# A change to a kernel

A Trainium2 kernel in raw Bass. Each change is traced through the code before it is run; then its result is given, and at the end why.

## The inputs

The reference program's inputs, by name, type and shape:

~~~text
L0_attn_x: float32 [2, 1024, 128]
L0_attn_in_proj_w: float32 [512, 128]
L0_attn_conv_w: float32 [256, 1, 3]
L0_attn_conv_b: float32 [256]
L0_attn_x_proj_w: float32 [96, 256]
L0_attn_dt_proj_w: float32 [256, 64]
L0_attn_dt_proj_b: float32 [256]
L0_attn_D_param: float32 [256]
L0_attn_out_proj_w: float32 [128, 256]
L0_ffn_w_gate: float32 [352, 128]
L0_ffn_w_up: float32 [352, 128]
L0_ffn_w_down: float32 [128, 352]
L1_attn_W_kv_down: float32 [128, 128]
L1_attn_W_k_up: float32 [128, 128]
L1_attn_W_v_up: float32 [128, 128]
L1_attn_W_q: float32 [128, 128]
L1_attn_W_q_rope: float32 [128, 32]
L1_attn_W_k_rope: float32 [128, 32]
L1_attn_W_o: float32 [128, 128]
L1_ffn_w_up: float32 [512, 128]
L1_ffn_w_down: float32 [128, 512]
~~~

## The kernel

This version passes the check below. Parts that the changes do not touch are left out, as marked.

~~~python
import math
from contextlib import ExitStack
import concourse.bass as bass
from concourse import mybir
from concourse.alu_op_type import AluOpType as ALU
ACT = mybir.ActivationFunctionType
F32 = mybir.dt.float32
F16 = mybir.dt.float16
BF16 = mybir.dt.bfloat16
I32 = mybir.dt.int32
AX = mybir.AxisListType.X
P = 128
BANK = 512
# ... lines 14 to 17 left out
MASKED = -1e30
ROUND = 1.5 * 2.0 ** 22
EXPONENT = 0x7F800000
ROPE, HD, NH, GH = 32, 8, 16, 4
SCORE_BANKS, MAX_BANKS, VALUE_BANK, SIDE_BANKS = (0, 1), (2, 3, 4), 5, (6, 7)
def attention_pieces(tiles):
    half = tiles // 2
    out = []
    for lo in (0, half):
        for kt in range(lo + half):
            first = max(kt, lo)
            out.append((kt, first * P, (lo + half - first) * P, lo // half))
    return out
def score_units(pieces):
    return [(p, list(range(h, h + BANK // w)))
            for p, (_, _, w, _) in enumerate(pieces) for h in range(0, GH, BANK // w)]
def maximum_units(tiles):
    out = []
    half = tiles // 2
    for part in (0, 1):
        for qt in range(half * part, tiles):
# ... lines 39 to 41 left out
            out += [(qt, list(range(h, h + per)), first, keys, part) for h in range(0, GH, per)]
    return out
def front_steps(b, tiles, cts):
    C = (0, 1)
    out = [("stats", "A", b, c) for c in C]
    for c in C:
        out += [("norm", "A", b, c), ("turn", "A", b, c)]
# ... lines 49 to 55 left out
    if b == 0:
        out += [("fp4_quant", 0)]
    out += [("drive", b, ct) for ct in range(cts)]
    out += [("scan", b, ct) for ct in range(cts)]
    out += [("glu", b, ct) for ct in range(cts)]
    out += [("skip", b, ct) for ct in range(cts)]
    if b == 0:
        out += [("fp4_turn", 0), ("fp4_quant", 1)]
    out += [("mix", b, c) for c in C]
    out += [("stats", "B", b, c) for c in C]
    for c in C:
        out += [("norm", "B", b, c)] + [("qx", b, c, part) for part in range(QUANT_PARTS)] + [("turn", "B", b, c)]
        if (b, c) == (0, 0):
            out += [("fp4_turn", 1)]
        if (b, c) == (0, 1):
            out += [("fp4_quant", 2), ("fp4_turn", 2)]
    for j in range(tiles // 2 + 1):
        if j < tiles // 2:
            out += [("gu", b, 2 * j), ("gu", b, 2 * j + 1), ("qh", b, j, 0), ("qh", b, j, 1)]
        if j:
            out += [("hq", b, 2 * j - 2), ("hq", b, 2 * j - 1)]
        if j < tiles // 2:
            out += [("qh", b, j, 2), ("qh", b, j, 3)]
        if j:
            out += [("down", b, 2 * j - 2), ("down", b, 2 * j - 1)]
        if j < tiles // 2:
            out += [("qh", b, j, 4), ("qh", b, j, 5)]
    if b == 0:
        out += [("rope_weights",)]
    out += [("stats", "C", b, c) for c in C]
    for c in C:
        out += [("norm", "C", b, c), ("turn", "C", b, c)]
    for c in C:
        out += [("ckv", b, c), ("q", b, c), ("k", b, c), ("rope", b, c), ("rope_split", b, c), ("v", b, c)]
    return out
def ternary_steps(b, tiles):
    C = (0, 1)
    out = []
    if b == 0:
        out += [("ternary_alpha",)] + [("ternary_quant", k, part) for k in (0, 1) for part in (0, 1)]
    out += [("stats", "D", b, c) for c in C] + [("norm", "D", b, c) for c in C] + [("rms", b, c) for c in C]
    for c in C:
        out += [("rescale", b, c), ("turn", "D", b, c)]
    if b == 0:
        for c in C:
            out += [("up", b, n) for n in range(c * tiles // 2, (c + 1) * tiles // 2)] + [("gelu", b, c)]
            for n in range(c * tiles // 2, (c + 1) * tiles // 2 + 1):
                if n < (c + 1) * tiles // 2:
                    out += [("hidden", b, n)]
                if n > c * tiles // 2:
                    out += [("down2", b, n - 1)]
            out += [("finish", b, c)]
        return out
    for n in range(tiles + 2):
        if n < tiles:
            out += [("up", b, n)]
        if 1 <= n <= tiles:
            out += [("hidden", b, n - 1)]
        if n >= 2:
            out += [("down2", b, n - 2)]
            if (n - 1) % (tiles // 2) == 0:
                out += [("finish", b, (n - 2) // (tiles // 2))]
    return out
LENGTHS = dict(stats=12, norm=9, turn=8, xs=12, conv=23, z=20, logit=13, drive=12, scan=12, glu=12, skip=12, mix=10, qx=6, gu=10,
# ... lines 120 to 126 stand in the diff
    put, done = [], 0
    for s in steps:
        put.append((first + (end - first) * done / total, s))
        done += LENGTHS[s[0]]
    return put
def schedule(B, tiles, cts, groups, pieces, units, n_max):
    n = len(pieces)
    ends = [max(p for p in range(n) if pieces[p][3] == h) for h in (0, 1)]
    last = B * groups
    front = front_steps(0, tiles, cts)
    behind_mixer = front.index(("stats", "B", 0, 0))
    before, beside = front[:behind_mixer], front[behind_mixer:]
    second = front_steps(1, tiles, cts)
    cut = second.index(("stats", "B", 1, 0))
    both = spread(beside, 0, 1) + spread(second[:cut], *MIXER_SPAN)
    start = before + [v[1] for v in sorted(both, key=lambda v: v[0])]
# ... lines 143 to 149 stand in the diff
            mine = [u for u in range(len(units)) if units[u][0] == p]
# ... lines 151 to 160 stand in the diff
                put.append((lag, ("take", i, h)))
                if i * 2 + h < 2 * last - 1:
                    put.append((lag + 6 / size, ("ops", i, h)))
        for j in range(n_max):
            put.append((i - 1 + MAX_SPAN[0] + (MAX_SPAN[1] - MAX_SPAN[0]) * j / n_max, ("max", i, j)))
        put.append((i - 1 + MAX_SPAN[1] + ROWS_LAG, ("max_rows", i)))
    for b in range(B - 1):
        for part in (0, 1):
            put.append(((b + 1) * groups + 0.15 + 0.04 * part, ("attn_turn", b, part)))
            put.append(((b + 1) * groups + 0.18 + 0.04 * part, ("attn_out", b, part)))
    put.sort(key=lambda v: v[0])
    out = start + [v[1] for v in put]
    out.append(("ops", last - 1, 1))
    out += [(name, B - 1, part) for name in ("attn_turn", "attn_out") for part in (0, 1)]
    return out + ternary_steps(1, tiles)
def filled_banks(step):
    if step[0] == "gu":
        return [step + (0,), step + (1,)]
    if step[0] == "mixer_weights":
        return [step + (n,) for n in range(4)]
    if step[0] == "ternary_quant":
        return [step] if step[2] else []
    single = ("turn", "xs", "z", "logit", "mix", "hq", "down", "ckv", "q", "k", "rope", "v", "up", "hidden", "fp4_turn",
              "ternary_alpha", "attn_turn", "attn_out")
    return [step] if step[0] in single else []
def place_banks(steps, B):
    last = max(n for n, s in enumerate(steps) if s[0] == "weigh")
    first = min(n for n, s in enumerate(steps) if s[0] == "max")
    everything = tuple(range(8))
    bank, k = {}, 0
    for n, s in enumerate(steps):
        for u in filled_banks(s):
            ring = everything if n < first else SIDE_BANKS
            if n > last:
                ring = everything[:6]
            elif s[0] in ("up", "hidden") or (s[0] == "turn" and s[1] == "D"):
                ring = SIDE_BANKS[:1]
            bank[u] = ring[k % len(ring)]
            k += 1
    return bank
def two_layer_program(nc, x_in, in_proj_w, conv_w, conv_b, x_proj_w, dt_proj_w, dt_proj_b, D_param,
                      out_proj_w, w_gate, w_up4, w_down4, W_kv_down, W_k_up, W_v_up, W_q, W_q_rope,
                      W_k_rope, W_o, w_up, w_down, rotary, out):
    B, T, D = x_in.shape
    TB = T // P
# ... lines 206 to 208 left out
    R = dt_proj_w.shape[1]
    NI = w_gate.shape[0]
    F = w_up.shape[0]
    FT = F // P
    SCALE = 1.0 / math.sqrt(HD + ROPE)
    G = NH // GH
    KR = 3 * ROPE + 3 * HD
    SLOTS = 3
    VS = HD + 1
    PIECES = attention_pieces(TB)
    SCORES = score_units(PIECES)
    MAXIMA = maximum_units(TB)
    NP, NS, NM = len(PIECES), len(SCORES), len(MAXIMA)
    STEPS = schedule(B, TB, CT, G, PIECES, SCORES, NM)
    BANKS = place_banks(STEPS, B)
    KPARTS = [(k, min(P, NI - k)) for k in range(0, NI, P)]
    scores_until = lambda p: sum(u[0] <= p for u in SCORES)
    half_end = [max(p for p in range(NP) if PIECES[p][3] == h) for h in (0, 1)]
    assert T == 2 * BANK and D == P and len(KPARTS) == 3
    def seq(stage, c):
        return 2 * "ABCD".index(stage) + c
    def scaled_seq(stage, c):
        return 2 * "BD".index(stage) + c + 1
    def score_bank(i, u):
        ring = SCORE_BANKS + MAX_BANKS[2:] * (i == B * G - 1)
        return ring[(NS * i + u) % len(ring)]
    def slot_dmas(i):
        loads = [8 if g % G < SLOTS else 2 for g in range(i % SLOTS, i + 1, SLOTS)]
        return 16 * sum(loads)
    def down_bank(b, c):
        return SIDE_BANKS[1] if b == 0 else SIDE_BANKS[c]
    def norm_seq(stage, b, c):
        return 2 * b + c if stage == "B" else 2 * B + 2 * b + c
    with ExitStack() as ctx:
        def sb(name, shape, dt=F32):
            return ctx.enter_context(nc.sbuf_tensor(name, shape, dt))
        def sem(name):
            return ctx.enter_context(nc.semaphore(name))
        bank = [ctx.enter_context(nc.psum_tensor(f"bank{i}", [P, BANK], F32)) for i in range(8)]
        x = sb("x", [P, B * TB, D])
        xn = [sb(f"xn{b}", [P, TB, D]) for b in range(B)]
        xT = [sb(f"xT{b}", [P, T]) for b in range(B)]
# ... lines 251 to 256 stand in the diff
        onesmat = sb("onesmat", [P, P])
        half_neg = sb("half_neg", [P, TH])
        half_pos = sb("half_pos", [P, TH])
        probs = [sb(f"probs{i}", [P, GH, BANK]) for i in range(2)]
        raw = probs[0][:].rearrange("p h q -> p (h q)")
        in_raw = raw[:, 0:2 * E].rearrange("p (n d) -> p n d", d=D)
        out_raw = raw[:, 2 * E:3 * E]
        wgu_raw = raw[:, 3 * E:3 * E + 6 * D].rearrange("p (i n d) -> p i n d", i=2, d=D)
        wd_raw = raw[:, 3 * E + 6 * D:3 * E + 6 * D + NI]
        winT = sb("winT", [P, 2 * E])
        woutT = sb("woutT", [P, CT, D])
        cw = sb("cw", [P, CT, 3])
        cb = sb("cb", [P, CT])
        dpar = sb("dpar", [P, CT])
        dtb = sb("dtb", [P, CT])
        dtw = sb("dtw", [P, CT, R])
        xpw = sb("xpw", [R, E])
        meanw = sb("meanw", [R, 1])
        gbias = sb("gbias", [P, 1])
        vrep = sb("vrep", [P, CT, P])
        xs = sb("xs", [P, CT, T + 2])
        xc = sb("xc", [P, CT, T])
        sz = sb("sz", [P, CT, T])
        gate = sb("gate", [P, T])
        drive = sb("drive", [P, CT, T])
        wguT = sb("wguT", [P, 2, NI])
        wdT = sb("wdT", [P, 3, D])
        QN = 2 * NI
        qa = sb("qa", [P, QN])
        qm = sb("qm", [P, QN])
        qr = [sb(f"qr{i}", [P, QN]) for i in range(2)]
        bmax = sb("bmax", [P, QN // BLOCK])
        bscale = [sb(f"bscale{i}", [P, QN // BLOCK]) for i in range(2)]
        binv = sb("binv", [P, QN // BLOCK])
        sgate = [sb(f"sgate{i}", [P, NI]) for i in range(2)]
        hprod = [sb(f"hprod{i}", [P, 2, NI]) for i in range(2)]
        hqT = [sb(f"hqT{i}", [P, 3, P]) for i in range(2)]
        wq = sb("wq", [P, D])
        wkd = sb("wkd", [P, D])
        wku = sb("wku", [P, D])
        wvu = sb("wvu", [P, D])
        wo = sb("wo", [P, D])
        wrope = sb("wrope", [P, 2, 2, ROPE])
# ... lines 300 to 305 left out
        Qs = [sb(f"Qs{i}", [P, GH, T], F16) for i in range(SLOTS)]
        Ks = [sb(f"Ks{i}", [P, GH, T], F16) for i in range(SLOTS)]
        vaug = [sb(f"vaug{b}", [P, TB * NH * VS + 32]) for b in range(B)]
        mx = [sb(f"mx{i}", [P, GH, TB]) for i in range(2)]
        my = [sb(f"my{i}", [P, GH, TH]) for i in range(2)]
        negm = [sb(f"negm{i}", [GH * TB, P], F16) for i in range(2)]
        oT = [sb(f"oT{i}", [P, BANK]) for i in range(2)]
        rden = sb("rden", [P, TH, GH])
        wt_raw = [drive[:, 0, k * F:(k + 1) * F] for k in range(2)]
        tern, tneg = (drive[:, 1, k * F:(k + 1) * F] for k in range(2))
        wupT = sz[:, 1, 0:F]
        wdnT = sz[:, 1, F:2 * F].rearrange("p (n d) -> p n d", d=D)
        up_out = xc[:].rearrange("p n t -> p (n t)")[:, 0:TH * F]
        hg_half = xs[:].rearrange("p n t -> p (n t)")[:, 0:TH * F]
        hg = [hg_half[:, i * F:(i + 1) * F] for i in range(TH)]
        hT = [gate[:, i * F:(i + 1) * F].rearrange("p (n k) -> p n k", k=P) for i in range(2)]
        junk = sz[:, 0, 0:F]
        asum = sb("asum", [P, 2])
        thr = sb("thr", [P, 4])
        ssq = sb("ssq", [P, TB])
        rms = sb("rms", [P, TB])
        rinv = sb("rinv", [P, TB])
        ss2 = sb("ss2", [P, TB])
        rms2 = sb("rms2", [P, TB])
        rinv2 = sb("rinv2", [P, TB])
        bst = [[sb(f"bst{b}_{i}", [P, TH, 6]) for i in range(2)] for b in range(B)]
        mv = [[sb(f"mv{b}_{i}", [P, TH, 2]) for i in range(2)] for b in range(B)]
        veps = [[sb(f"veps{b}_{i}", [P, TH]) for i in range(2)] for b in range(B)]
        rstd = [[sb(f"rstd{b}_{i}", [P, TH]) for i in range(2)] for b in range(B)]
        scratch = nc.dram_tensor("split_scratch", (B, 2, NH, 3, HD, T), F16, kind="Internal").ap()
        x_dram = x_in.rearrange("b (n p) d -> p (b n) d", p=P)
        out_dram = out.rearrange("b (n p) d -> p (b n) d", p=P)
        n_load = {"x0": 1, "x1": 1, "x2": 1, "mixer": 8, "fp4": 5, "att": 8, "tern": 2}
        s_load = {n: sem("load_" + n) for n in n_load}
        s_ident, s_ones, s_pad = map(sem, ("ident", "ones", "pad"))
        s_stats, s_rstd, s_norm, s_xn, s_xnT, s_xT = (
            [sem(f"{name}{b}") for b in range(B)] for name in ("stats", "rstd", "norm", "xn", "xnT", "xT"))
        (s_wprep, s_wcopied, s_vrep, s_xs, s_raw, s_xc, s_z, s_tz, s_sz, s_logit, s_tgate, s_gates, s_drive, s_scan, s_glu, s_y, s_mix,
         s_x1) = map(sem, ("wprep", "wcopied", "vrep", "xs", "raw", "xc", "z", "tz", "sz", "logit", "tgate", "gates", "drive", "scan",
                           "glu", "y", "mix", "x1"))
        s_round = sem("round")
        (s_w4, s_w4T, s_w4c, s_gu, s_sg, s_hp, s_hq, s_hqT, s_hqc, s_dn, s_x2) = map(
            sem, ("w4", "w4T", "w4c", "gu", "sg", "hp", "hq", "hqT", "hqc", "dn", "x2"))
# ... lines 349 to 356 stand in the diff
        s_own = {e: sem("own_" + e) for e in ("dve", "act", "pool")}
        def linker(eng, name):
            n = [0]
            def count_own(ins):
                n[0] += 1
                ins.then_inc(s_own[name], 1)
                return n[0]
            def link(ins):
                eng.wait_ge(s_own[name], count_own(ins))
            return link, count_own
        def loaded(eng, name):
            eng.wait_ge(s_load[name], 16 * n_load[name])
        blocks = lambda v: v.rearrange("p (n k) -> p n k", k=BLOCK)
        spread_out = lambda v, n: v[:, 0:n // BLOCK, None].broadcast_to((P, n // BLOCK, BLOCK))
        def quantized(kind, *args):
            if kind == "w":
                n, = args
                v = wgu_raw[:, n].rearrange("p n d -> p (n d)") if n < 2 else wd_raw
                return v, 3 * D if n < 2 else NI, s_w4, n + 1
            if kind == "x":
                b, c = args
                return xn[b][:, c * TH:(c + 1) * TH, :].rearrange("p n d -> p (n d)"), TH * D, s_xn[b], scaled_seq("B", c)
            b, j = args
            J = b * TH + j
            return hprod[J % 2][:].rearrange("p n d -> p (n d)"), 2 * NI, s_hq, J + 1
        def run(parts):
            for name, *args in STEPS:
                if name in parts:
                    parts[name](*args)
        block = ctx.enter_context(nc.Block())
        @block.sync
        def _(sp):
            sp.dma_start(x[:, 0:TH, :], x_dram[:, 0:TH, :]).then_inc(s_load["x0"], 16)
            sp.dma_start(x[:, TH:TB, :], x_dram[:, TH:TB, :]).then_inc(s_load["x1"], 16)
            by_tile = lambda v: v.rearrange("(n p) -> p n", p=P)
            for dst, src in ((in_raw, in_proj_w.rearrange("(n p) d -> p n d", p=P)), (cw[:], conv_w.rearrange("(n p) a k -> p n (a k)", p=P)),
                             (cb[:], by_tile(conv_b)), (dpar[:], by_tile(D_param)), (dtb[:], by_tile(dt_proj_b)),
                             (dtw[:], dt_proj_w.rearrange("(n p) r -> p n r", p=P)), (xpw[:], x_proj_w[0:R, :]), (out_raw, out_proj_w)):
                sp.dma_start(dst, src, allow_slow_non_contiguous=True).then_inc(s_load["mixer"], 16)
            sp.wait_ge(s_pad, 1)
            for i, w in enumerate((w_gate, w_up4)):
                sp.dma_start(wgu_raw[:, i, 0:2, :], w[0:2 * P, :].rearrange("(n p) d -> p n d", p=P)).then_inc(s_load["fp4"], 16)
                sp.dma_start(wgu_raw[0:NI - 2 * P, i, 2, :], w[2 * P:NI, :]).then_inc(s_load["fp4"], 16)
# ... lines 400 to 409 left out
            def load_slot(i):
                b, g = divmod(i, G)
                s = i % SLOTS
                sp.wait_ge(s_rope, 2 * b + 2)
                if i >= SLOTS:
                    sp.wait_ge(s_sps, NS * (i - SLOTS + 1))
                if g < SLOTS:
                    for slot, rope, order in ((Qs[s], rsplit[b][0:ROPE], (0, 0, 1)), (Ks[s], rsplit[b][ROPE:2 * ROPE], (0, 1, 0))):
                        for k, n in enumerate(order):
                            sp.dma_start(slot[ROPE * k:ROPE * (k + 1), :, :], rope[:, n:n + 1, :].broadcast_to((ROPE, GH, T))).then_inc(s_slot[s], 16)
                sp.wait_ge(s_stored, 96 * (b + 1))
                for k, slot in enumerate((Qs[s], Ks[s])):
                    src = scratch[b, k].rearrange("h k d t -> (k d) h t")[:, GH * g:GH * g + GH, :]
                    sp.dma_start(slot[3 * ROPE:KR, :, :], src).then_inc(s_slot[s], 16)
            sp.wait_ge(s_ones, 1)
            for b in range(B):
                if b == 1:
                    sp.wait_ge(s_y, CT * B)
                    sp.dma_start(wt_raw[0].rearrange("p (n d) -> p n d", d=D), w_up.rearrange("(n p) d -> p n d", p=P)).then_inc(s_load["tern"], 16)
                    sp.dma_start(wt_raw[1], w_down).then_inc(s_load["tern"], 16)
                store_split(b)
                for g in range(G):
                    load_slot(G * b + g)
            for h in range(2 * B):
                sp.wait_ge(s_x4, h + 1)
                sp.dma_start(out_dram[:, h * TH:(h + 1) * TH, :], x[:, h * TH:(h + 1) * TH, :]).then_inc(s_out, 16)
            sp.wait_ge(s_out, 16 * 2 * B)
        @block.gpsimd
        def _(pool):
            link, _ = linker(pool, "pool")
            nc.gpsimd.memset(zerof[:], 0.0)
            link(nc.gpsimd.memset(zerob[:], 0.0))
            nc.gpsimd.affine_select(out=ident[:], in_=zerof[:], compare_op=ALU.not_equal, fill=1.0, base=0,
                                    pattern=[[-1, P]], channel_multiplier=1).then_inc(s_ident, 1)
            nc.gpsimd.memset(half_neg[:], -0.5)
            nc.gpsimd.memset(half_pos[:], 0.5)
            nc.gpsimd.memset(meanmat[:], 1.0 / E)
            nc.gpsimd.memset(onesmat[:], 1.0)
            nc.gpsimd.memset(xs[:, :, 0:1], 0.0)
            link(nc.gpsimd.memset(xs[:, :, T + 1:T + 2], 0.0))
            link(nc.gpsimd.memset(wgu_raw[64:P, :, 2, :], 0.0))
            pool.sem_inc(s_pad, 1)
            def rest_of_constants():
                nc.gpsimd.affine_select(out=identb[:], in_=zerob[:], compare_op=ALU.not_equal, fill=1.0, base=0,
# ... lines 454 to 459 stand in the diff
                    ins = nc.gpsimd.memset(vaug[b][:], 1.0)
                ins.then_inc(s_ones, 1)
            def stats(stage, b, c):
                n = seq(stage, c)
                pool.wait_ge(s_stats[b], n + 1)
                if n >= 2:
                    pool.wait_ge(s_norm[b], n - 1)
                link(nc.gpsimd.tensor_scalar(veps[b][n % 2][:], mv[b][n % 2][:, :, 1], LN_EPS, 0.0, ALU.add, ALU.add))
                nc.gpsimd.tensor_tensor(rstd[b][n % 2][:], veps[b][n % 2][:], half_neg[:], ALU.pow).then_inc(s_rstd[b], 1)
            def turn(stage, b, c):
                if (stage, b, c) == ("A", 0, 1):
                    rest_of_constants()
            def rms_of(b, c):
                n = 2 * b + c
                v = rms[:, c * TH:(c + 1) * TH]
                pool.wait_ge(s_ssq, n + 1)
                link(nc.gpsimd.tensor_tensor(v, ssq[:, c * TH:(c + 1) * TH], half_pos[:], ALU.pow))
                nc.gpsimd.tensor_scalar(v, v, 1.0 / math.sqrt(D), RMS_EPS, ALU.mult, ALU.add).then_inc(s_rms, 1)
            def finish(b, c):
                v = rms2[:, c * TH:(c + 1) * TH]
                pool.wait_ge(s_ss2, b * TB + (c + 1) * TH)
                link(nc.gpsimd.tensor_tensor(v, ss2[:, c * TH:(c + 1) * TH], half_pos[:], ALU.pow))
                nc.gpsimd.tensor_scalar(v, v, 1.0 / math.sqrt(F), RMS_EPS, ALU.mult, ALU.add).then_inc(s_rms2, 1)
            def glu(b, ct):
                if b == 0:
                    return
                pool.wait_ge(s_scan, CT * b + ct + 1)
                pool.wait_ge(s_sz, 4 * b + 2 * ct + 2)
                nc.gpsimd.tensor_tensor(drive[:, ct, :], drive[:, ct, :], sz[:, ct, :], ALU.mult).then_inc(s_glu, 1)
            n_round = [0]
            def quant_end(*what):
                src, n, done, _ = quantized(*what)
                k = n_round[0] % 2
                n_round[0] += 1
                pool.wait_ge(s_round, n_round[0])
                nc.gpsimd.tensor_tensor(blocks(src), blocks(qr[k][:, 0:n]), spread_out(bscale[k], n), ALU.mult).then_inc(done, 1)
            def fp4_quant(n):
                quant_end("w", n)
            def qx(b, c, part):
                if part == QUANT_PARTS - 1:
                    quant_end("x", b, c)
# ... lines 501 to 512 stand in the diff
                return slice(c * BANK, (c + 1) * BANK)
            def turn(stage, b, c):
                n = seq(stage, c)
                act.wait_ge(s_xnT[b], n + 1)
                nc.scalar.copy(xT[b][:, half(c)], bank[BANKS["turn", stage, b, c]][:]).then_inc(s_xT[b], 1)
            def mixer_weights():
                act.wait_ge(s_wprep, 1)
                nc.scalar.copy(winT[:, 0:E], bank[BANKS["mixer_weights", 0]][:, 0:E])
                nc.scalar.mul(winT[:, E:2 * E], bank[BANKS["mixer_weights", 0]][:, E:2 * E], 0.5).then_inc(s_wcopied, 1)
                act.wait_ge(s_wprep, 2)
                nc.scalar.copy(woutT[:], bank[BANKS["mixer_weights", 1]][:, 0:E].rearrange("p (n d) -> p n d", d=D)).then_inc(s_wcopied, 1)
                act.wait_ge(s_wprep, 3)
                src = bank[BANKS["mixer_weights", 2]]
                nc.scalar.copy(meanw[:], src[0:R, 0:1])
                nc.scalar.mul(gbias[:], src[:, 8:9], 0.5).then_inc(s_wcopied, 1)
            def xs_of(b, ct, c):
                src = bank[BANKS["xs", b, ct, c]]
                act.wait_ge(s_xs, 4 * b + 2 * ct + c + 1)
                if b:
                    act.wait_ge(s_xc, CT * b)
                    act.wait_ge(s_mix, 2 * b)
                nc.scalar.activation(xc[:, ct, half(c)], src[:], ACT.Identity, bias=cb[:, ct:ct + 1], scale=cw[:, ct, 1:2])
                nc.scalar.copy(xs[:, ct, 1 + c * BANK:1 + (c + 1) * BANK], src[:]).then_inc(s_raw, 1)
            def z_of(b, ct, c):
                act.wait_ge(s_z, 4 * b + 2 * ct + c + 1)
                if b:
                    act.wait_ge(s_glu, CT * b)
                src = bank[BANKS["z", b, ct, c]][:]
                if b:
                    nc.scalar.activation(sz[:, ct, half(c)], src, ACT.Tanh).then_inc(s_tz, 1)
                else:
                    nc.scalar.activation(sz[:, ct, half(c)], src, ACT.Silu, scale=2.0).then_inc(s_sz, 1)
            def logit(b, c):
                src = bank[BANKS["logit", b, c]]
                act.wait_ge(s_logit, 2 * b + c + 1)
                if b:
                    act.wait_ge(s_scan, CT * b)
                nc.scalar.activation(gate[:, half(c)], src[:], ACT.Tanh, bias=gbias[:], scale=0.5).then_inc(s_tgate, 1)
            def fp4_turn(n):
                src = bank[BANKS["fp4_turn", n]]
                act.wait_ge(s_w4T, n + 1)
                if n == 0:
# ... lines 555 to 596 left out
            def max_rows(i):
                act.wait_ge(s_mT, i + 1)
                if i >= 2:
                    act.wait_ge(s_mrow, 16 * (i - 1))
                nc.scalar.mul(negm[i % 2][:], bank[MAX_BANKS[0]][0:GH * TB, 0:P], -1.0).then_inc(s_negm, 1)
                act.wait_ge(s_negm, i + 1)
                act.wait_ge(s_slot[i % SLOTS], slot_dmas(i))
                act.dma_start(Qs[i % SLOTS][KR:KR + 1, :, :], negm[i % 2][:]).then_inc(s_mrow, 16)
            def score(i, u):
                p, heads = SCORES[u]
                n = NP * i + p
                w = PIECES[p][2]
                act.wait_ge(s_sps, NS * i + u + 1)
                if n >= 2:
                    act.wait_ge(s_pv, n - 1)
                h0, nh = heads[0], len(heads)
                src = bank[score_bank(i, u)][:, 0:nh * w].rearrange("p (h q) -> p h q", q=w)
                nc.scalar.activation(probs[n % 2][:, h0:h0 + nh, 0:w], src, ACT.Exp, scale=SCALE).then_inc(s_exp, 1)
            def take(i, h):
                act.wait_ge(s_pv, NP * i + half_end[h] + 1)
                if i >= 1:
                    act.wait_ge(s_ops, 2 * (i - 1) + h + 1)
                nc.scalar.copy(oT[h][:], bank[VALUE_BANK][:]).then_inc(s_oT, 1)
            def attn_turn(b, c):
                act.wait_ge(s_aTps, 2 * b + c + 1)
                nc.scalar.copy(xT[b][:, half(c)], bank[BANKS["attn_turn", b, c]][:]).then_inc(s_aT, 1)
# ... lines 623 to 632 left out
            def rms_of(b, c):
# ... lines 634 to 638 left out
                link(ins)
# ... lines 640 to 653 left out
            def square(b, t):
                i = b * TB + t
                act.wait_ge(s_gelu, i + 1)
                link(nc.scalar.activation(junk, hg[t % TH], ACT.Square, accum_out=ss2[:, t:t + 1]))
# ... lines 658 to 666 left out
            link, _ = linker(act, "act")
            run(dict(turn=turn, mixer_weights=mixer_weights, xs=xs_of, z=z_of, logit=logit, fp4_turn=fp4_turn, gu=gu, hq=hq,
                     ckv=ckv, q=high("q", s_qps, 0, s_qhi), k=high("k", s_kps, 2, s_khi), v=values, max_rows=max_rows,
                     score=score, take=take, attn_turn=attn_turn, ternary_alpha=ternary_alpha, ternary_quant=ternary_quant,
                     rms=rms_of, up=up, gelu=gelu, hidden=hidden))
        @block.vector
        def _(dve):
            link, count_own = linker(dve, "dve")
            xtiles = lambda b, c: x[:, b * TB + c * TH:b * TB + (c + 1) * TH, :]
            def stats(stage, b, c):
# ... lines 677 to 683 left out
                else:
                    dve.wait_ge(s_x3, 2 * b + c + 1)
                for t in range(TH):
                    ins = nc.vector.bn_stats(bst[b][n % 2][:, t, :], x[:, b * TB + c * TH + t, :])
                link(ins)
# ... lines 689 to 704 left out
            def conv(b, ct):
                dve.wait_ge(s_raw, 4 * b + 2 * ct + 2)
                link(nc.vector.scalar_tensor_tensor(out=xc[:, ct, :], in0=xs[:, ct, 0:T], scalar=cw[:, ct, 0:1],
# ... lines 708 to 718 left out
            def glu(b, ct):
# ... lines 720 to 736 left out
            def quant(part, *what):
                src, n, done, count = quantized(*what)
                if part == 0:
                    quant_ends.append((done, count))
# ... lines 741 to 747 left out
                if part == 0:
                    link(nc.vector.tensor_reduce(bmax[small], blocks(src), AX, ALU.max, apply_absolute_value=True))
                    link(nc.vector.tensor_scalar(scale[small], bmax[small], 1.0 / 6.0, 1e-12, ALU.mult, ALU.max))
# ... lines 751 to 753 left out
                elif part == 2:
                    link(nc.vector.tensor_scalar(qm[:, 0:n].bitcast(I32), qa[:, 0:n].bitcast(I32), EXPONENT, None, ALU.bitwise_and))
# ... lines 756 to 761 left out
                quant_count.append(count_own(ins))
            def fp4_quant(n):
# ... lines 764 to 768 left out
            def qx(b, c, part):
# ... lines 770 to 783 left out
            def gu(b, t):
# ... lines 785 to 787 left out
                if b:
                    link(nc.vector.scalar_tensor_tensor(out=sgate[i % 2][:], in0=sgate[i % 2][:], scalar=1.0,
# ... lines 790 to 793 left out
            def qh(b, j, part):
# ... lines 795 to 822 left out
            def rope_split(b, c):
                h = slice(c * BANK, (c + 1) * BANK)
                dve.wait_ge(s_rturn, 2 * b + c + 1)
                link(nc.vector.tensor_tensor(rsum[:], rsum[:], rot[:], ALU.add))
                link(nc.vector.tensor_copy(rsplit[b][:, 0, h], rsum[:]))
                nc.vector.tensor_tensor(rsplit[b][:, 1, h], rsum[:], rsplit[b][:, 0, h], ALU.subtract).then_inc(s_rope, 1)
            def maximum(i, j):
                qt, heads, _, keys, part = MAXIMA[j]
                dve.wait_ge(s_mps, NM * i + j + 1)
                if j == 0 and i >= 2:
                    dve.wait_ge(s_mT, i - 1)
                src = bank[MAX_BANKS[j % len(MAX_BANKS)]][:, 0:len(heads) * keys].rearrange("p (h k) -> p h k", k=keys)
                h0, h1 = heads[0], heads[-1] + 1
                dst = my[i % 2][:, h0:h1, qt - TH] if part else mx[i % 2][:, h0:h1, qt]
                nc.vector.tensor_reduce(dst, src, AX, ALU.max).then_inc(s_mx, 1)
            def max_rows(i):
                dve.wait_ge(s_mx, NM * (i + 1))
                v = mx[i % 2][:, :, TH:TB]
                nc.vector.tensor_tensor(v, v, my[i % 2][:], ALU.max).then_inc(s_m, 1)
            def ops(i, h):
                b, g = divmod(i, G)
                dve.wait_ge(s_ops, 2 * i + h + 1)
                o = bank[MAX_BANKS[h]][:].rearrange("p (n h c) -> p n h c", h=GH, c=32)
                link(nc.vector.reciprocal(rden[:], o[:, :, :, HD]))
                dst = xn[b][:, h * TH:(h + 1) * TH, GH * HD * g:GH * HD * (g + 1)].rearrange("p n (h c) -> p n h c", c=HD)
                nc.vector.tensor_tensor(dst, o[:, :, :, 0:HD], rden[:][:, :, :, None].broadcast_to((P, TH, GH, HD)),
                                        ALU.mult).then_inc(s_attn, 1)
                dve.wait_ge(s_attn, 2 * i + h + 1)
# ... lines 851 to 855 left out
            def ternary_quant(k, part):
                w = wt_raw[k]
                if part == 0:
                    dve.wait_ge(s_thr, 1)
                    link(nc.vector.tensor_scalar(tneg, w, thr[:, 2 + k:3 + k], None, ALU.is_lt))
                    link(nc.vector.scalar_tensor_tensor(out=tern, in0=w, scalar=thr[:, k:k + 1], in1=tneg, op0=ALU.is_gt, op1=ALU.subtract))
                else:
                    link(nc.vector.tensor_tensor(tern, tern, w, ALU.subtract))
                    nc.vector.tensor_tensor(w, w, tern, ALU.add).then_inc(s_tern, 1)
            def rescale(b, c):
                dve.wait_ge(s_rms, 2 * b + c + 1)
                dve.wait_ge(s_norm[b], seq("D", c) + 1)
                link(nc.vector.reciprocal(rinv[:, c * TH:(c + 1) * TH], rms[:, c * TH:(c + 1) * TH]))
# ... lines 869 to 877 left out
            def finish(b, c):
                dve.wait_ge(s_rms2, 2 * b + c + 1)
                link(nc.vector.reciprocal(rinv2[:, c * TH:(c + 1) * TH], rms2[:, c * TH:(c + 1) * TH]))
# ... lines 881 to 887 left out
            run(dict(stats=stats, norm=norm, mixer_weights=mixer_weights, conv=conv, z=z_of, logit=logit, drive=drive_of, scan=scan, glu=glu, skip=skip,
                     mix=residual("mix", s_mix, s_x1), fp4_quant=fp4_quant, qx=qx, gu=gu, qh=qh, down=down, rope_weights=rope_weights,
                     q=low("q", 0, s_qhi, s_qlo), k=low("k", 2, s_khi, s_klo), rope=rope, rope_split=rope_split, max=maximum,
                     max_rows=max_rows, ops=ops, attn_out=residual("attn_out", s_wops, s_x3), ternary_alpha=ternary_alpha,
                     ternary_quant=ternary_quant, rescale=rescale, hidden=hidden, finish=finish))
        @block.tensor
        def _(pe):
# ... lines 895 to 900 left out
            def mm(o, l, r, start=True, stop=True):
                return nc.tensor.matmul(o, l, r, start=start, stop=stop)
# ... lines 903 to 908 left out
            def turn(stage, b, c):
# ... lines 910 to 914 left out
                dst = claim(BANKS["turn", stage, b, c], s_xT[b], n + 1)
                turns(dst, [xn[b][:, c * TH + t, :] for t in range(TH)]).then_inc(s_xnT[b], 1)
            def mixer_weights():
# ... lines 918 to 923 left out
                for ct in range(CT):
                    mm(dst[0:R, 0:1], dtw[:, ct, :], meanmat[:, 0:1], ct == 0, ct == CT - 1)
                for ct in range(CT):
                    ins = mm(dst[:, 8:9], meanmat[:], dtb[:, ct:ct + 1], ct == 0, ct == CT - 1)
# ... lines 928 to 930 left out
                for ct in range(CT):
                    ins = mm(dst[:, ct:ct + 1], xpw[:, ct * P:(ct + 1) * P], meanw[:])
                ins.then_inc(s_wprep, 1)
            def in_proj(name, offset, filled, consumed):
                def part(b, ct, c):
# ... lines 936 to 939 left out
                    mm(dst[:], winT[:, offset + ct * P:offset + (ct + 1) * P], xT[b][:, half(c)]).then_inc(filled, 1)
                return part
            def logit(b, c):
# ... lines 943 to 945 left out
                for ct in range(CT):
                    ins = mm(dst[:], vrep[:, ct, :], xc[:, ct, half(c)], ct == 0, ct == CT - 1)
                ins.then_inc(s_logit, 1)
            def mix(b, c):
# ... lines 950 to 952 left out
                for t in range(TH):
                    q = (c * TH + t) * P
                    for ct in range(CT):
                        ins = mm(dst[:, t * D:(t + 1) * D], xc[:, ct, q:q + P], woutT[:, ct, :], ct == 0, ct == CT - 1)
# ... lines 957 to 966 left out
            def gu(b, t):
# ... lines 968 to 970 left out
                for k in range(2):
                    dst = claim(BANKS["gu", b, t, k], s_hp, i + 1)
                    ins = mm(dst[:, 0:NI], xT[b][:, t * P:(t + 1) * P], wguT[:, k, :])
# ... lines 974 to 981 left out
            def down(b, t):
# ... lines 983 to 986 left out
                for m, (k0, k) in enumerate(KPARTS):
                    ins = mm(dst[:, 0:D], hqT[i % 2][0:k, m, :], wdT[0:k, m, :], m == 0, m == 2)
                ins.then_inc(s_dn, 1)
            def project(name, weight, filled, consumed):
                def part(b, c):
# ... lines 992 to 998 left out
                    dst = claim(BANKS[name, b, c], consumed, 2 * b + c + 1)
                    mm(dst[:], weight[:], src[:, half(c)]).then_inc(filled, 1)
                return part
            def rope(b, c):
                pe.wait_ge(s_wrope, 1)
                pe.wait_ge(s_ckvT, 2 * b + c + 1)
                dst = claim(BANKS["rope", b, c], s_rturn, 2 * b + c + 1)
                for turned in range(2):
                    for k, src in enumerate((xT[b], ckvT)):
                        r = ROPE * (2 * turned + k)
                        ins = mm(dst[r:r + ROPE, :], wrope[:, k, turned, :], src[:, half(c)])
                ins.then_inc(s_rps, 1)
            def values(b, c):
                pe.wait_ge(s_ckvT, 2 * b + c + 1)
                dst = claim(BANKS["v", b, c], s_v, 2 * b + c + 1)
                for t in range(TH):
                    q = (c * TH + t) * P
                    ins = mm(dst[:, t * D:(t + 1) * D], ckvT[:, q:q + P], wvu[:])
                ins.then_inc(s_vps, 1)
            def maximum(i, j):
                s = i % SLOTS
                qt, heads, k0, keys, _ = MAXIMA[j]
                if j == 0:
                    pe.wait_ge(s_slot[s], slot_dmas(i))
                dst = claim(MAX_BANKS[j % len(MAX_BANKS)], s_mx, NM * i + j + 1)
                diag = k0 + keys == (qt + 1) * P
                for n, h in enumerate(heads):
                    o = dst[:, n * keys:(n + 1) * keys]
                    ins = mm(o, Qs[s][0:KR, h, qt * P:(qt + 1) * P], Ks[s][0:KR, h, k0:k0 + keys], True, not diag)
                    if diag:
                        ins = mm(o[:, keys - P:keys], identb[:], mask_qk[:], False, True)
                ins.then_inc(s_mps, 1)
            def max_rows(i):
                pe.wait_ge(s_m, i + 1)
                dst = claim(MAX_BANKS[0], s_negm, i + 1)
                nc.tensor.transpose(dst[0:GH * TB, 0:P], mx[i % 2][:].rearrange("p h t -> p (h t)"), ident[:]).then_inc(s_mT, 1)
            def score(i, u):
                s = i % SLOTS
                p, heads = SCORES[u]
                kt, q0, w, _ = PIECES[p]
                if u == 0:
                    pe.wait_ge(s_mrow, 16 * (i + 1))
                n = NS * i + u
# ... lines 1042 to 1056 stand in the diff
                q = q0 - h2 * BANK
                for h in range(GH):
                    v0 = (kt * NH + GH * g + h) * VS
                    ins = mm(bank[VALUE_BANK][32 * h:32 * h + 32, q:q + w], vaug[b][:, v0:v0 + 32], probs[(NP * i + p) % 2][:, h, 0:w],
                             kt == 0, p == half_end[h2])
                ins.then_inc(s_pv, 1)
            def ops(i, h):
                pe.wait_ge(s_oT, 2 * i + h + 1)
                dst = claim(MAX_BANKS[h], s_attn, 2 * i + h + 1)
                turns(dst, [oT[h][:, t * P:(t + 1) * P] for t in range(TH)]).then_inc(s_ops, 1)
            def attn_turn(b, c):
                pe.wait_ge(s_attn, 2 * G * (b + 1))
                dst = claim(BANKS["attn_turn", b, c], s_aT, 2 * b + c + 1)
                turns(dst, [xn[b][:, c * TH + t, :] for t in range(TH)]).then_inc(s_aTps, 1)
            def attn_out(b, c):
                pe.wait_ge(s_aT, 2 * b + c + 1)
                dst = claim(BANKS["attn_out", b, c], s_x3, 2 * b + c + 1)
                for t in range(TH):
                    q = (c * TH + t) * P
                    ins = mm(dst[:, t * D:(t + 1) * D], xT[b][:, q:q + P], wo[:])
                ins.then_inc(s_wops, 1)
            def ternary_alpha():
                pe.wait_ge(s_asum, 1)
                dst = claim(BANKS["ternary_alpha",], s_thr, 1)
                mm(dst[:, 0:2], onesmat[:], asum[:]).then_inc(s_alpha, 1)
            def ternary_quant(k, part):
                if part:
                    pe.wait_ge(s_tern, k + 1)
                    dst = claim(BANKS["ternary_quant", k, 1], s_tc, k + 1)
                    turns(dst, [wt_raw[k][:, n * P:(n + 1) * P] for n in range(FT)]).then_inc(s_tT, 1)
            def up(b, t):
                i = b * TB + t
                pe.wait_ge(s_tc, 2)
                pe.wait_ge(s_xT[b], seq("D", t // TH) + 1)
                dst = claim(BANKS["up", b, t], *((s_gelu, i + 1) if b else (s_upc, i + 1)))
                mm(dst[:], xT[b][:, t * P:(t + 1) * P], wupT).then_inc(s_up, 1)
            def hidden(b, t):
                i = b * TB + t
                pe.wait_ge(s_gelu, i + 1)
                dst = claim(BANKS["hidden", b, t], s_hT, i + 1)
                turns(dst, [hg[t % TH][:, n * P:(n + 1) * P] for n in range(FT)]).then_inc(s_hTps, 1)
            def down2(b, t):
                i = b * TB + t
# ... lines 1100 to 1104 left out
                for n in range(FT):
                    ins = mm(dst[:, t % TH * D:(t % TH + 1) * D], hT[i % 2][:, n, :], wdnT[:, n, :], n == 0, n == FT - 1)
                ins.then_inc(s_dn2, 1)
            pe.wait_ge(s_ident, 1)
            run(dict(turn=turn, mixer_weights=mixer_weights, xs=in_proj("xs", 0, s_xs, s_raw), z=in_proj("z", E, s_z, s_sz),
                     logit=logit, mix=mix, fp4_turn=fp4_turn, gu=gu, hq=hq, down=down, ckv=project("ckv", wkd, s_ckv, s_ckvT),
                     q=project("q", wq, s_qps, s_qlo), k=project("k", wku, s_kps, s_klo), rope=rope, v=values, max=maximum,
                     max_rows=max_rows, score=score, weigh=weigh, ops=ops, attn_turn=attn_turn, attn_out=attn_out,
# ... lines 1113 to 1122 left out
def kernel(**inputs):
# ... lines 1124 to 1128 left out
    for name in _INS:
        a = np.ascontiguousarray(inputs[name])
        arrays[name + "_dram"] = a
        args.append(nc.dram_tensor(name + "_dram", a.shape, mybir.dt.from_np(a.dtype), kind="ExternalInput").ap())
# ... lines 1133 to 1135 left out
    args.append(nc.dram_tensor("rotary_dram", table.shape, F32, kind="ExternalInput").ap())
    args.append(nc.dram_tensor("out_dram", shape, F32, kind="ExternalOutput").ap())
# ... lines 1138 to 1140 left out
~~~

## The check

Each version is built for the chip and then run in the instruction-level simulator with its race detector on. The run must end, and the outputs must be finite and agree with the reference within bounds. A version can fail by a data race, a semaphore race, a deadlock, NaN or inf, wrong values, a read of memory that it has not written, or a refusal by the build. The simulator fills memory that was never written with NaN and refuses most reads of bytes that still belong to an earlier tile.

## Change 1, to the kernel above

~~~diff
--- before.py
+++ after.py
@@ -120,7 +120,6 @@
                qh=7, hq=6, down=5, ckv=9, q=9, k=9, v=6, rope=14, rope_split=12, rms=8, rescale=8, ternary_alpha=14,
                ternary_quant=12, fp4_quant=45, fp4_turn=6, rope_weights=2, up=8, gelu=20, hidden=8, down2=9, finish=10)
 MAX_SPAN, ROWS_LAG = (-0.08, 0.85), 0.01
-WEIGH_LAG = (1, 0)
 MIXER_SPAN, FRONT_SPAN, TERNARY_SPAN = (0, 0.8), (-1.8, -1.3), (0.4, -0.15)
 def spread(steps, first, end):
     total = sum(LENGTHS[s[0]] for s in steps)
@@ -143,7 +142,6 @@
     put = spread(second[cut:], FRONT_SPAN[0], groups + FRONT_SPAN[1])
     put += spread(ternary_steps(0, tiles), groups + TERNARY_SPAN[0], last + TERNARY_SPAN[1])
     size = 2 * len(units)
-    diagonal = [p for p in range(n) if pieces[p][1] == pieces[p][0] * P]
     for i in range(last):
         at = 0
         for p in range(n):
@@ -151,10 +149,8 @@
             for u in mine:
                 put.append((i + at / size, ("score", i, u)))
                 at += 2
-            if p in diagonal:
-                put.append((i + (at - 0.5) / size, ("causal", i, p)))
             after = [u for u in range(len(units)) if units[u][0] == p + 1]
-            lag = i + (at + 2 * len(after) - 1 + WEIGH_LAG[p in diagonal]) / size
+            lag = i + (at + 2 * len(after) - 1) / size
             put.append((lag, ("weigh", i, p)))
             if p in ends:
                 h = ends.index(p)
@@ -251,6 +247,7 @@
         ident = sb("ident", [P, P])
         identb = sb("identb", [P, P], BF16)
         mask_qk = sb("mask_qk", [P, P], BF16)
+        mask_kq = sb("mask_kq", [P, P], BF16)
         zerob = sb("zerob", [P, P], BF16)
         zerof = sb("zerof", [P, P])
         meanmat = sb("meanmat", [P, P])
@@ -349,8 +346,8 @@
         (s_wrope, s_qps, s_qhi, s_qlo, s_kps, s_khi, s_klo, s_ckv, s_ckvT, s_rps, s_rturn, s_rope, s_vps, s_v, s_stored) = map(
             sem, ("wrope", "qps", "qhi", "qlo", "kps", "khi", "klo", "ckv", "ckvT", "rps", "rturn", "rope", "vps", "v", "stored"))
         s_slot = [sem(f"slot{i}") for i in range(SLOTS)]
-        (s_mps, s_mx, s_m, s_mT, s_negm, s_mrow, s_sps, s_exp, s_causal, s_pv, s_oT, s_ops, s_attn, s_aTps, s_aT, s_wops, s_x3) = map(
-            sem, ("mps", "mx", "m", "mT", "negm", "mrow", "sps", "exp", "causal", "pv", "oT", "ops", "attn", "aTps", "aT", "wops", "x3"))
+        (s_mps, s_mx, s_m, s_mT, s_negm, s_mrow, s_sps, s_exp, s_pv, s_oT, s_ops, s_attn, s_aTps, s_aT, s_wops, s_x3) = map(
+            sem, ("mps", "mx", "m", "mT", "negm", "mrow", "sps", "exp", "pv", "oT", "ops", "attn", "aTps", "aT", "wops", "x3"))
         (s_asum, s_alpha, s_thr, s_tern, s_tT, s_tc, s_ssq, s_rms, s_up, s_upc, s_gelu, s_ss2, s_hTps, s_hT, s_dn2, s_rms2, s_x4,
          s_out) = map(sem, ("asum", "alpha", "thr", "tern", "ternT", "ternc", "ssq", "rms", "up", "upc", "gelu", "ss2", "hTps", "hT",
                             "dn2", "rms2", "x4", "out"))
@@ -454,6 +451,8 @@
                                         pattern=[[-1, P]], channel_multiplier=1)
                 link(nc.gpsimd.affine_select(out=mask_qk[:], in_=zerob[:], compare_op=ALU.is_ge, fill=MASKED, base=0,
                                              pattern=[[-1, P]], channel_multiplier=1))
+                link(nc.gpsimd.affine_select(out=mask_kq[:], in_=zerob[:], compare_op=ALU.is_ge, fill=MASKED, base=0,
+                                             pattern=[[1, P]], channel_multiplier=-1))
                 for i in range(SLOTS):
                     link(nc.gpsimd.memset(Ks[i][96:P, :, :], 1.0))
                 for b in range(B):
@@ -501,12 +500,7 @@
             def qh(b, j, part):
                 if part == QUANT_PARTS - 1:
                     quant_end("h", b, j)
-            def causal(i, p):
-                v = probs[(NP * i + p) % 2][:, :, 0:P]
-                pool.wait_ge(s_exp, NS * i + scores_until(p))
-                nc.gpsimd.affine_select(out=v, in_=v, compare_op=ALU.is_ge, fill=0.0, base=0,
-                                        pattern=[[0, GH], [1, P]], channel_multiplier=-1).then_inc(s_causal, 1)
-            run(dict(stats=stats, fp4_quant=fp4_quant, qx=qx, qh=qh, causal=causal, turn=turn, rms=rms_of, finish=finish, glu=glu))
+            run(dict(stats=stats, fp4_quant=fp4_quant, qx=qx, qh=qh, turn=turn, rms=rms_of, finish=finish, glu=glu))
         @block.scalar
         def _(act):
             def half(c):
@@ -1042,15 +1036,15 @@
                 dst = claim(score_bank(i, u), s_exp, n + 1)
                 for m, h in enumerate(heads):
                     o = dst[:, m * w:(m + 1) * w]
-                    ins = mm(o, Ks[s][0:KR + 1, h, kt * P:(kt + 1) * P], Qs[s][0:KR + 1, h, q0:q0 + w])
+                    diag = q0 == kt * P
+                    ins = mm(o, Ks[s][0:KR + 1, h, kt * P:(kt + 1) * P], Qs[s][0:KR + 1, h, q0:q0 + w], True, not diag)
+                    if diag:
+                        ins = mm(o[:, 0:P], identb[:], mask_kq[:], False, True)
                 ins.then_inc(s_sps, 1)
             def weigh(i, p):
                 b, g = divmod(i, G)
                 kt, q0, w, h2 = PIECES[p]
-                if q0 == kt * P:
-                    pe.wait_ge(s_causal, TB * i + kt + 1)
-                else:
-                    pe.wait_ge(s_exp, NS * i + scores_until(p))
+                pe.wait_ge(s_exp, NS * i + scores_until(p))
                 pe.wait_ge(s_v, 2 * b + kt // TH + 1)
                 if kt == 0:
                     claim(VALUE_BANK, s_oT, 2 * i + h2 + 1)
~~~

### Trace

1. Hunks in order.
- Constants: `WEIGH_LAG = (1, 0)` goes.
- `schedule`: `diagonal` and every `("causal", i, p)` step go. The lag of `("weigh", i, p)` becomes `at + 2 * len(after) - 1` for all pieces.
- Buffers: new `mask_kq` [128,128] BF16, 256 bytes per partition.
- Semaphores: `s_causal` goes from both the tuple and the name list.
- Pool constants: one more linked `affine_select` writes `mask_kq`.
- Pool: `causal`, which rewrote `probs[..][:, :, 0:P]`, goes, along with its entry in `run`.
- PE `score`: a diagonal piece gets a second matmul, `identb` by `mask_kq`, into `o[:, 0:P]` with start False.
- PE `weigh`: always waits on `s_exp`.

2. Shapes. T=1024, so TB=8. `attention_pieces(8)` gives kt 0..3 at widths 512, 384, 256, 128. It then gives kt 0..4 at 512 with q0=512, and kt 5, 6, 7 at 384, 256, 128. NP=12. Units are 4+4+2+1+20+4+2+1 = 38 = NS, so size=76. Diagonal pieces (`q0 == kt * P`) are p=0..3 and p=8..11. Pieces 4..7 are not diagonal, which is right: keys 0..511 all precede queries 512..1023.

3. Schedule order: does an earlier weigh break anything? Diagonal pieces used offset 0 and keep -1. Pieces 4..7 used +1 and now come one tick earlier. For p=4, `at` after its scores is 30 and `after` has 4 units, so the weigh moves from 38 to 37. Scores of p=5 stand at 30, 32, 34, 36 and those of p=6 begin at 38, so weigh 4 lies between them. Among its inputs are the exps of p=4 (scores at 22..28) and `claim(VALUE_BANK, s_oT, 2 * i + h2 + 1)`, met by `take(i, 0)` at 29. Both stand earlier in STEPS.
The ACT wait `act.wait_ge(s_pv, n - 1)` for p=6 needs weigh 4, at 37 before 38. For p=7, scores of p=8 end just before its weigh, with the same shape.

4. Ends of a group. For p=3, `at`=22 and the lag is 29, as before; `take` is at 29 and `ops` at 35. For p=11, `at`=76 and the lag is 75. For p=10, `at`=74 plus 2·1-1 also gives 75. That is a tie, but both divide the same integer by the same size and the sort is stable, so weigh 10 precedes weigh 11. Both were diagonal before, so the tie is old. `take(i, 1)` is appended after weigh 11 at the same key. No cycle arises, because the moved weigh waits only on earlier steps.

5. Banks: does `place_banks` shift? It depends on the first `max`, the last `weigh` and the order of bank-filling steps. `causal` and `weigh` are in neither branch of `filled_banks`, and the last weigh (i=last-1, p=11) keeps its key. The moved weighs are not the last one. `BANKS` comes out unchanged.

6. Removed block and its waits. `causal` waited on `s_exp` at `NS * i + scores_until(p)` and incremented `s_causal`; only `weigh` waited on that. Now weigh waits for the same `s_exp` count directly: i=0, p=0 gives 4; p=3 gives 11; i=1, p=11 gives 76. ACT alone increments `s_exp`, in order. Probs reuse: p writes `probs[n % 2]` after weigh n-2, through `s_pv`. With Pool's `causal` rewrite gone, only the ACT write and PE read of these bytes remain in the attention steps, and both directions are ordered.

7. Did Pool lean on the lost `s_exp` wait for other hazards? Overwriting `rms2` at b=1 must follow the DVE read in `finish(0, c)`. Pool's `stats("D", 1, c)` waits `s_stats[1]`, raised by DVE steps that stand after `finish(0, c)`, whose read of `rms2` is a linked reciprocal. `veps` and `rstd` reuse waits on `s_norm[b]`. `quant_end` waits on `s_round`. Those orders do not pass through `causal`.

8. Mask contents. `affine_select` with pattern `[[1, P]]` and multiplier -1 evaluates q - k on partition k and column q. Where it is at least 0, `zerob` is kept; otherwise -1e30 is filled. The score output has keys on partitions (the `Ks` slice is stationary) and queries on columns. `identb`.T times `mask_kq` is the mask in that same orientation. Columns `o[:, 0:P]` are queries q0..q0+127 with q0=kt·128, so keys above the query are masked. This matches the old select, `[1, P]` with multiplier -1.

9. Accumulation. For p=1, w=384, one head per bank: start True writes columns 0..383 and sets their bits; the mask matmul adds to 0..127. For p=2, w=256, two heads share a bank. The second head's start clears the whole bank's bits, as the Trainium skill's PSUM page says of the first matmul of a group. Could that lose head 0's sum? Head 0's mask matmul is issued before head 1's start, and the TensorEngine page states matmuls complete in program order; only bits are cleared, not data. For p=3, four heads of 128 follow the same pattern. The increment sits on the last `ins`, the mask matmul of the last head, so ACT sees finished sums.

10. Operands and values. fp16 score operands are followed by bf16 mask operands, each pair being of one dtype; PSUM is fp32 and the mask matmul's stationary operand is 128 by 128. Exp receives about -1e30 times SCALE (1/√40), finite, and its low saturation is 0. Unmasked entries get exactly 0 added. Row KR still carries the negative maximum, and each query's diagonal key stays unmasked, so the denominator is not zero.

11. Is `mask_kq` written before PE reads it? The new select is linked, so Pool waits for its completion before the `Ks` memsets, `vaug` and `s_ones`. SP waits `s_ones` before any slot load. `maximum` waits `s_slot`, and `score` waits `s_mrow`, whose DMA ACT issues after its own `s_slot` wait. The chain reaches PE. `identb` is issued earlier on the Pool queue and is already read by `maximum` after the same chain.

12. Space grows by 256 bytes. Some allocations are left out, so a total cannot be formed; printed ones come to roughly 180 KB of about 208 KiB, and the unseen rope buffers take more. A small residual doubt remains.

13. Weighing. No fault is found. The riskiest new access is the partial accumulation into a bank shared by several heads. It is closed by its place directly after its own head's start matmul, with `ins.then_inc(s_sps, 1)` on the last one. The forecast is that the version passes.

Verdict before the run: it passes the check (chance of passing: 93 in 100).

### Result

The version passed the check. It also gave the right result on a Trainium2 chip.

## Why change 1 passed

A near version failed with a data race:

~~~text
RaceCondition: Serialization hazard (Pool instruction with Q7 core 6 writing SBUF partitions 96-111 then Pool instruction with Q7 core 0 writing SBUF partitions 96-111): the earlier instruction is Pool instruction #22 and engine Pool is only synchronized with Pool instructions through #21 when the current instruction issues; two Q7 cores both reading, or both writing, the same 16 SBUF partitions at the same time can corrupt data and hang the Pool engine (seen on trn2 hardware). Make the Pool engine wait for the earlier instruction's completion before it issues the current one.
Earlier instruction:
[cut]
~~~

From that version to this one:

~~~diff
--- before.py
+++ after.py
@@ -452,6 +452,6 @@
                 link(nc.gpsimd.affine_select(out=mask_qk[:], in_=zerob[:], compare_op=ALU.is_ge, fill=MASKED, base=0,
                                              pattern=[[-1, P]], channel_multiplier=1))
-                nc.gpsimd.affine_select(out=mask_kq[:], in_=zerob[:], compare_op=ALU.is_ge, fill=MASKED, base=0,
-                                        pattern=[[1, P]], channel_multiplier=-1)
+                link(nc.gpsimd.affine_select(out=mask_kq[:], in_=zerob[:], compare_op=ALU.is_ge, fill=MASKED, base=0,
+                                             pattern=[[1, P]], channel_multiplier=-1))
                 for i in range(SLOTS):
                     link(nc.gpsimd.memset(Ks[i][96:P, :, :], 1.0))
~~~

The new Pool write is the easiest place to break. `mask_kq[:]` starts at partition 0, so Q7 core 6 writes partitions 96-111. The next Pool instruction, the memset of `Ks[i][96:P, :, :]`, starts at partition 96, so core 0 writes the same 96-111. The tensors differ; the partitions do not.

Consecutive Pool instructions do not hold the cores together, as the Trainium skill's GPSIMD page says. That page speaks of stale reads. The rule for two cores writing the same 16 partitions at once comes from the message.

The line that keeps it right is `link(nc.gpsimd.affine_select(out=mask_kq[:], ...))`, whose `eng.wait_ge(s_own[name], count_own(ins))` makes Pool wait for completion before the memset issues. The near version differs only in lacking that `link`. Its message names cores 6 and 0 on 96-111 and says Pool is synchronized only through #21 when #22 matters. The instruction text is cut, so that #22 is the `mask_kq` select and the later one the first `Ks` memset is likely, though the partitions and the differing lines fit nothing else. In the kernel before the change, the linked `mask_qk` select stood directly before the memset and gave the same protection.

Masking itself holds because `q0 == kt * P` selects the diagonal pieces and each mask matmul directly follows its own head's start matmul.

The trace in hindsight. The forecast was right. Step 11 decided it: it says Pool waits for the linked select before the `Ks` memsets. It used that only to show that `mask_kq` is written before PE reads it, and never named the hazard of two Q7 cores on partitions 96-111, so the sharpest risk was closed without being tested. One detail is false: step 10 has exp of about -1e30 end in the low saturation. On the Trainium skill's page on ScalarE activation tables the low saturation takes exponents below the first binade, that is, small magnitudes, and an input this large in magnitude takes the high saturation of the negative side; the value 0 that the step needs is not affected. The recount gives 38 units, size 76, weigh 4 at 37, weighs 10 and 11 both at 75, and exp counts 4, 11 and 76. Step 10's value of 0 for exp at about -1e30 rested on inference, and step 12's space total on left-out allocations; the passing build and right values on the chip settle both.

To carry over. When a Pool instruction is added next to one whose operand starts at another partition, map each operand's cores from its own start and check for a completion wait between the two wherever different cores touch the same 16 partitions, even in different tensors.
